# A change to a kernel

A Trainium2 kernel in raw Bass. Each change is traced through the code before it is run; then its result is given, and at the end why.

## The inputs

From the reference program:

~~~python
kernel_name = 'mk_macaron_d1_jaxref_r8_10a83b'
~~~

The reference program's inputs, by name, type and shape:

~~~text
L0_attn_x: float32 [16, 512, 128]
L0_attn_Wq: float32 [128, 128]
L0_attn_bq: float32 [128]
L0_attn_Wk: float32 [128, 128]
L0_attn_bk: float32 [128]
L0_attn_Wv: float32 [128, 128]
L0_attn_bv: float32 [128]
L0_attn_Wo: float32 [128, 128]
L0_attn_bo: float32 [128]
L0_attn_rel_emb: float32 [511, 8]
L0_ffn_ln_gamma: float32 [128]
L0_ffn_ln_beta: float32 [128]
L0_ffn_router_w: float32 [8, 128]
L0_ffn_gate_up_w: float32 [8, 768, 128]
L0_ffn_down_w: float32 [8, 128, 384]
L0_ffn_shared_gate_up_w: float32 [256, 128]
L0_ffn_shared_down_w: float32 [128, 128]
~~~

## The kernel

This version passes the check below. Parts that the changes do not touch are left out, as marked.

~~~python
from contextlib import ExitStack
import numpy as np
import concourse.bass as bass
from concourse import mybir
F32 = mybir.dt.float32
F32R = mybir.dt.float32r
BF16 = mybir.dt.bfloat16
I32 = mybir.dt.int32
U32 = mybir.dt.uint32
ALU = mybir.AluOpType
ACT = mybir.ActivationFunctionType
AX = mybir.AxisListType.X
P = 128
D = 128
B, L = 16, 512
TOK = B * L
NT = TOK // P
JT = L // P
NB = NT // JT
E, FF, SFF = 8, 384, 128
TOPK = 2
FC = FF // P
TR = 2 * P
REG = TOK + TR
ET = (TOPK * TOK) // TR + E - 1
DX = D + 1
NPAD = (TR // P) * E
SPARE = NPAD + (TR // P) * (ET - (TOPK * TOK) // TR)
EARLY = 4
NA = EARLY * TOPK * 8 * P // TR - E
JP = 2 * JT
H, HD = 16, 8
MAXLEN = 256
LN_EPS = 1e-5
A8 = 8
NQ = L // A8
GT = 16
NG = NQ // GT
RELW = L + NQ - 1
KEYS32 = L // 32
REC = 3 * L
RING = 3
NPAIR = 3
BANKS = 2 * NPAIR
NS = 4
AHEAD = 2
VAT = (5, 9, 13, 17)
XT = 14
NORM = (VAT[-1] - GT) // 2 + 2
class Sems:
    def __init__(self, nc, ctx, prefix):
        self.nc, self.ctx, self.prefix, self.made = nc, ctx, prefix, {}
    def __call__(self, name):
        if name not in self.made:
            self.made[name] = self.ctx.enter_context(self.nc.semaphore(f"{self.prefix}_{name}"))
        return self.made[name]
def wait(eng, *pairs):
    pairs = [(s, v) for s, v in pairs if not (isinstance(v, int) and v <= 0)]
    for _, v in pairs:
        if not isinstance(v, int):
            eng.compute_val(v)
    for s, v in pairs:
        eng.wait_ge(s, v)
class Step:
    def __init__(self, lap, r, u=4):
        self.i, self.r, self.u = lap, r, u
    def n(self, off=0):
        return self.i * self.u + (self.r + off)
    def slot(self, off=0, ring=4):
        return (self.r + off) % ring
    def lap(self, off=0, ring=4):
        return self.i * (self.u // ring) + (self.r + off) // ring
    def pairs(self, off):
        return self.i * 2 + ((self.r + off) // 2 + 1)
    def pair(self, off):
        return (self.r + off) // 2 % 2
    def on(self, off, count):
        return not isinstance(self.i, int) or 0 <= self.n(off) < count
def run_steps(eng, first, last, loop_from, loop_to, emit, u=4):
    for s in range(first, loop_from):
        emit(Step(s // u, s % u, u))
    with eng.Fori(loop_from // u, loop_to // u) as i:
        for r in range(u):
            emit(Step(i, r, u))
    for s in range(loop_to, last):
        emit(Step(s // u, s % u, u))
class Chain:
    def __init__(self, eng, sem, base=0):
        self.eng, self.sem, self.base, self.k = eng, sem, base, 0
    def __call__(self, ins):
        ins.then_inc(self.sem, 1)
        self.k += 1
    def hold(self, k=None):
        wait(self.eng, (self.sem, self.base + (self.k if k is None else k)))
def flat(ap):
    return ap.rearrange("p a b -> p (a b)")
def build(nc, T):
    with ExitStack() as top:
        def sb(ctx, name, shape, dt=F32):
            return ctx.enter_context(nc.sbuf_tensor(name, shape, dt))
        def ps(ctx, name, shape):
            return ctx.enter_context(nc.psum_tensor(name, shape, F32))
        def dram(name, shape):
            return nc.dram_tensor(name, shape, F32).ap()
        XR = sb(top, "residual", [P, NT, D])
# ... lines 106 to 114 left out
        K = dict(nc=nc, T=T, sb=sb, ps=ps, XR=XR, ident=ident, mhalf=mhalf, eps=eps, gam=gam, bet=bet, xd=xd, yd=yd,
                 rec=rec, otd=otd)
        for name, shape, dt in (("rT", [P, E], F32), ("w8", [P, E], F32), ("erow", [P, E], F32), ("sgT", [P, SFF], F32),
# ... lines 118 to 121 left out
                                ("wv", [P, D], F32), ("bq", [P, 1], F32), ("bk", [P, 1], F32), ("bv", [P, 1], F32),
                                ("relw", [P, RELW], F32), ("mask", [P, A8], F32), ("maskp", [P, A8], F32),
                                ("sel", [P, P], F32)):
            K[name] = sb(top, "c_" + name, shape, dt)
        K["batch0"] = sb(top, "c_batch0", [P, 7 * L])
        K["KT0"] = K["batch0"][:, 0:2 * L].rearrange("p (c n) -> p c n", c=2)
        K["QA0"], K["QB0"] = (K["batch0"][:, k * L:(k + 2) * L].rearrange("p (c a t) -> p c a t", c=2, a=A8) for k in (2, 4))
        K["VT0"] = K["batch0"][:, 6 * L:]
        K["Os"] = [sb(top, f"c_Os{q}", [P, L]) for q in range(4)]
        K["s_os"] = [top.enter_context(nc.semaphore(f"attn_in{q}")) for q in range(4)]
        K["s_in0"] = top.enter_context(nc.semaphore("qkv_in0"))
# ... lines 133 to 135 left out
def ffn(K, tag, last):
    nc, sb = K["nc"], K["sb"]
    with ExitStack() as c:
        R = dict(
            DD=sb(c, tag + "_pdiff", [P, NT]),
# ... lines 141 to 150 left out
def route(K, tag, R, add_attention):
    nc, T, sb, ps, XR, ident, gam, bet, mhalf, eps, xd, yd = (
        K[k] for k in ("nc", "T", "sb", "ps", "XR", "ident", "gam", "bet", "mhalf", "eps", "xd", "yd"))
# ... lines 154 to 158 left out
    NS = TR // P
    XR8, YR, FAR = 8, 16, 4
    WCH = E * 2 * FF // NB
    NR = 8
    with ExitStack() as c:
# ... lines 164 to 168 left out
        mv = sb(c, tag + "_mv", [P, NT, 2])
        rs = sb(c, tag + "_rs", [P, NT])
        vf = sb(c, tag + "_vf", [P, JP])
        half = sb(c, tag + "_half", [P, JP], I32)
# ... lines 173 to 180 left out
        M = [sb(c, f"{tag}_M{q}", [P, JP, E], BF16) for q in range(2)]
# ... lines 182 to 191 left out
        to = [sb(c, f"{xtag}_to{q}", [P, NS], U32) for q in range(YR)]
# ... lines 193 to 209 left out
        S = Sems(nc, c, tag)
# ... lines 211 to 217 left out
        if add_attention:
            s_os = K["s_os"]
            s_o, s_oa = S("oproj"), S("oadded")
        else:
            s_xa = [S(f"x_in{q}") for q in range(3)]
            s_late, s_w0 = S("late"), S("w_first")
        SX = Sems(nc, c, xtag)
# ... lines 225 to 228 left out
        KA, KC, KD, KE, KR = 8, JT, 18, 8, 12
        NW0, NW, NLATE = 4, 10, 11 + 2 * A8
        SC = 16 * TOPK * JT
        PAIRS = NB // 2
        pads = T["pads"].bitcast(F32)
        def tokens(k):
            return slice(JT * k, JT * k + JT)
        def pad(eng, e):
            row = eng.value_load(row0[0:1, e:e + 1], min_val=0, max_val=E * REG - TR)
            eng.dma_start(xd[bass.ds(row, TR), :], pads[TR * e:TR * e + TR, :]).then_inc(s_x, 16)
        def expert(eng, s, off):
            return eng.value_load(tab[0:1, 0, bass.ds(s.n(off), 1)], min_val=0, max_val=E - 1)
        block = c.enter_context(nc.Block())
        @block.sync
        def _(sp):
            def load_weights(k):
                wait(sp, (s_lo, k - 1))
                sp.dma_start(Wf[k % 2][:], T["WguT"][:, WCH * k:WCH * k + WCH]).then_inc(s_wf[k % 2], 16)
            def load_attention(k):
                wait(sp, (s_o, k - 3))
                sp.dma_start(Os[k % 4][:], K["otd"][k:k + 1, :, :].rearrange("a p n -> (a p) n")).then_inc(s_os[k % 4], 16)
            def load_late():
                for k, t in (("wo", "WoT"), ("bob", "bo"), ("wq", "WqT"), ("wk", "WkT"), ("wv", "WvT"), ("bq", "bq"),
                             ("bk", "bk"), ("bv", "bv"), ("mask", "maska"), ("maskp", "maskp"), ("sel", "sumsel")):
                    sp.dma_start(K[k][:], T[t]).then_inc(s_late, 16)
                for a in range(A8):
                    off = L - 1 - (NQ - 1) - NQ * a
                    for p0 in (a * HD, 64 + a * HD):
                        sp.dma_start(K["relw"][p0:p0 + HD, :], T["relT"][:, off:off + RELW]).then_inc(s_late, 16)
            def load_rows(s):
                q = s.slot()
                row = sp.value_load(tab[0:1, 1, bass.ds(s.n(), 1)], min_val=0, max_val=(E * REG + (SPARE - NPAD) * P) // TR - 1)
                wait(sp, (s_tx, s.n(1 - XR8)), (s_to, s.n(1 - XR8)), (s_ld[q], 16 * s.lap()))
                sp.dma_start(Xs[s.slot(0, XR8)], xd[bass.ds(row * TR, TR), :].rearrange("(g p) d -> p g d", p=P)
                             ).then_inc(s_ld[q], 16)
            if first:
                xv = T["x"].rearrange("(n p) d -> p n d", p=P)
                sp.dma_start(XR[:, 0:8, :], xv[:, 0:8, :]).then_inc(s_xa[0], 16)
                for k in range(2):
                    load_weights(k)
                sp.dma_start(XR[:, 8:24, :], xv[:, 8:24, :]).then_inc(s_xa[1], 16)
                sp.wait_ge(s_w, 16 * NW)
                sp.dma_start(XR[:, 24:64, :], xv[:, 24:64, :]).then_inc(s_xa[2], 16)
            else:
                for k in range(2):
                    load_weights(k)
            sp.dma_start(Wd[:], T["WdT"]).then_inc(s_wd, 16)
            for k in range(2, NB):
                load_weights(k)
                if first and k == NB // 2:
                    load_late()
                if add_attention and k + 2 < NB:
                    load_attention(k + 2)
            sp.wait_ge(s_tab, 2)
            for q in range(4):
                sp.wait_ge(s_sc[q], SC * (2 * EARLY // 4))
            for n in range(XR8):
                load_rows(Step(0, n, XR8))
            sp.dma_start(xd[E * REG:, :], pads[NPAD * P:, :]).then_inc(s_x, 16)
            sp.wait_ge(s_row, 1)
            for e in range(E):
                pad(sp, e)
            sp.wait_ge(s_wd, 16)
            if first:
                sp.wait_ge(s_late, 16 * NLATE)
            run_steps(sp, XR8, NA, XR8, NA, load_rows, XR8)
            sp.wait_ge(s_tab, 4)
            sp.wait_ge(s_x, 16 * (E + 1))
            for q in range(4):
                sp.wait_ge(s_sc[q], SC * (NB // 4))
            run_steps(sp, NA, ET, NA, ET // XR8 * XR8, load_rows, XR8)
        @block.gpsimd
        def _(pool):
            if first:
                pool.wait_ge(s_w, 16 * NW)
            for p in range(PAIRS):
                steps = (2 * p, 2 * p + 1)
                for s in steps:
                    wait(pool, (s_sc[s % 4], SC * (s // 4)))
                    for k in range(TOPK):
                        nc.gpsimd.tensor_copy(n0[k][s % NR][:, :, D].bitcast(U32), tid[:, k, tokens(s)]).then_inc(s_id, 1)
                wait(pool, (s_E, KE * (p + 1)))
                for s in steps:
                    wait(pool, (s_nb, s + 1), (s_id, TOPK * (s + 1)))
                    for j in range(JT):
                        for k in range(TOPK):
                            t = JT * s + j
                            pool.indirect_dma_start(xd, bass.IndirectOffsetOnAxis(idx[:, k, t:t + 1], 0),
                                                    n0[k][s % NR][:, j, :], None).then_inc(s_sc[s % 4], 16)
            for q in range(4):
                pool.wait_ge(s_sc[q], SC * (NB // 4))
            for n in range(ET):
                q, y = n % 4, n % YR
                wait(pool, (s_to, n + 1), (s_y, n + 1), (s_st[q], 16 * NS * (n // 4)))
                for g in range(NS):
                    pool.indirect_dma_start(yd, bass.IndirectOffsetOnAxis(to[y][:, g:g + 1], 0), Ys[y][:, g, :],
                                            None).then_inc(s_st[q], 16)
            for q in range(4):
                pool.wait_ge(s_st[q], 16 * NS * ((ET - q + 3) // 4))
        @block.vector
        def _(dve):
# ... lines 330 to 334 left out
            def bc(col):
                return col.unsqueeze(2).broadcast_to([P, JP, E])
            def residual(s):
                return XR[:, tokens(s), :]
            def add_attn(s):
                wait(dve, (s_o, s + 1))
                tt(residual(s), residual(s), psE[:], ALU.add).then_inc(s_oa, 1)
            def stats(s):
                if add_attention:
                    wait(dve, (s_oa, s + 1))
                elif s in (0, 2, 6):
                    dve.wait_ge(s_xa[(0, 2, 6).index(s)], 16)
                wait(dve, (s_A, KA * (s - 1)))
                for j in range(JT):
                    nc.vector.bn_stats(st[s % 2][:, j, :], XR[:, JT * s + j, :]).then_inc(s_A, 1)
            def aggr(s, j):
                wait(dve, (s_A, KA * s + JT))
                nc.vector.bn_aggr(mv[:, JT * s + j, :], st[s % 2][:, j, :]).then_inc(s_A, 1)
            def refine(p, i):
                ch = Chain(dve, s_rs, KR * p + i)
# ... lines 355 to 371 left out
            def normalize(s):
                wait(dve, (s_rs, KR * (s // 2 + 1)), (s_sc[s % 4], SC * ((s - NR) // 4 + 1)))
                for j in range(JT):
                    t = JT * s + j
                    ts(n0[0][s % NR][:, j, 0:D], XR[:, t, :], mv[:, t, 0:1], rs[:, t:t + 1], ALU.subtract, ALU.mult
                       ).then_inc(s_C, 1)
            def hidden(s):
                wait(dve, (s_sg, s + 1), (s_dn, s - 1))
                tt(h[s % 2][:], psU[:], sg[s % 2][:], ALU.mult).then_inc(s_h, 1)
            def shared(s):
                wait(dve, (s_dn, s + 1))
                stt(out=residual(s), in0=psY[:], scalar=0.5, in1=residual(s), op0=ALU.mult, op1=ALU.add
                    ).then_inc(s_add, 1)
            def low(s):
                w = slice(WCH * s, WCH * s + WCH)
                wait(dve, (s_hi, s + 1))
                tt(Wl[:, w], Wf[s % 2][:], Wh[:, w].bitcast(F32), ALU.subtract).then_inc(s_lo, 1)
# ... lines 389 to 406 left out
                def between():
                    if 0 < p and p + 1 < PAIRS and at[0] < KR:
                        refine(p + 1, at[0])
                        at[0] += 1
# ... lines 411 to 447 left out
            def counted(base):
                cv(tt(cnt[:], run[:], erow[:], ALU.subtract))
                cv.hold()
                cv(ts(ti[:, 0, :], cnt[:], float(base), None, ALU.add))
                cv.hold()
                cv(ts(ti[:, 1, :], ti[:, 0, :], TR.bit_length() - 1, None, ALU.logical_shift_right))
                cv.hold()
                cv(copy(tf[:], ti[:, 1, :]))
            def upto(of):
                cv.hold()
                cv(tt(m[:], lower[:], of[:].unsqueeze(1).broadcast_to([P, E, E]), ALU.mult))
                cv.hold()
                cv(reduce_sum(incl[:], m[:], AX))
            def reached(n):
                cv.hold()
                cv(tt(cm[:, 0:n, :], tau[:, 0:n].unsqueeze(2).broadcast_to([1, n, E]),
                      incl[0:1, :].unsqueeze(1).broadcast_to([1, n, E]), ALU.is_ge))
                cv.hold()
                cv(reduce_sum(tv[:, 0, 0:n], cm[:, 0:n, :], AX))
            def weighted(n, by):
                cv.hold()
                cv(tt(cm[:, 0:n, :], cm[:, 0:n, :], by[0:1, :].unsqueeze(1).broadcast_to([1, n, E]), ALU.mult))
                cv.hold()
                cv(reduce_sum(tv[:, 1, 0:n], cm[:, 0:n, :], AX))
# ... lines 472 to 526 left out
            def split(s, off):
                q, t = s.slot(off, 2), s.slot(off, YR)
                e = expert(dve, s, off)
                wait(dve, (s_xf, s.n(off + 1)), (x_gu, s.n(off - 1)))
                copy(Xh[q][:], Xf[q]).then_inc(s_hl, 1)
                copy(Th[q][:], Wh[:, bass.ds(e * (2 * FF), 2 * FF)].bitcast(F32)).then_inc(s_hl, 1)
                wait(dve, (s_hl, 3 * s.n(off) + 1))
                tt(Xl[q][:], Xf[q], Xh[q][:].bitcast(F32), ALU.subtract).then_inc(s_hl, 1)
                wait(dve, (s_ld[s.slot(off)], 16 * (s.lap(off) + 1)), (s_st[s.slot(off)], 16 * NS * s.lap(off - 12)))
                copy(to[t][:], Xs[s.slot(off, XR8)][:, :, D].bitcast(U32)).then_inc(s_to, 1)
            def tile(s):
# ... lines 538 to 544 left out
                if s.on(0, ET):
                    q = s.slot(0, 2)
                    wait(dve, (x_sg, 2 * s.n() + 1), (x_dn, s.n(-1)))
                    if isinstance(s.i, int) and s.n() == 0:
                        wait(dve, (s_h, NB), (s_dn, NB))
                    tt(xh[q][:, 0:2, :], psGU[q][2], xsg[q][:, 0:2, :], ALU.mult).then_inc(x_h, 1)
                    wait(dve, (x_sg, 2 * s.n(1)))
                    tt(xh[q][:, 2, :], psGU[q][1][:, 1, :], xsg[q][:, 2, :], ALU.mult).then_inc(x_h, 1)
            if first:
                cv(nc.vector.memset(zero[:], 0.0))
# ... lines 555 to 573 left out
            def next_stats(s, k):
                if add_attention:
                    add_attn(s)
                stats(s)
                low(k)
                for j in range(JT):
                    aggr(s, j)
            def best(p, ch):
                lg = psL[:, 0:JP * E].rearrange("p (j e) -> p j e", e=E)
                wait(dve, (s_lg, 2 * p + 2))
                ch(reduce_max(v[:, 0, :], lg, AX))
                if p > 0:
                    shared(2 * p - 1)
                ch.hold()
                ch(tt(z[:], lg, bc(v[:, 0, :]), ALU.subtract))
# ... lines 589 to 640 left out
        def _(act):
# ... lines 642 to 648 left out
            def transposed(s):
                wait(act, (s_tp, s + 1), (s_gu, s - 1))
                nc.scalar.activation(nT[s % 2][:], psT[s % 2][:], ACT.Identity, bias=bet[:], scale=gam[:]).then_inc(s_nT, 1)
            def high(s):
                act.wait_ge(s_wf[s % 2], 16 * (s // 2 + 1))
                nc.scalar.activation(Wh[:, WCH * s:WCH * s + WCH], Wf[s % 2][:], ACT.Copy).then_inc(s_hi, 1)
            def copy_rows(s):
                act.wait_ge(s_C, KC * (s + 1))
                nc.scalar.activation(n0[1][s % NR][:, :, 0:D], n0[0][s % NR][:, :, 0:D], ACT.Copy).then_inc(s_nb, 1)
            def gate(s):
                wait(act, (s_gu, s + 1), (s_h, s - 1))
                nc.scalar.activation(sg[s % 2][:], psG[:], ACT.Silu).then_inc(s_sg, 1)
# ... lines 661 to 676 left out
            def xf(s, off):
                wait(act, (s_tx, s.n(off + 1)), (s_hl, 3 * s.n(off - 1)))
                nc.scalar.activation(Xf[s.slot(off, 2)], bank[0][:, 0:TR], ACT.Identity, bias=bet[:], scale=gam[:]
                                     ).then_inc(s_xf, 1)
            def weights(s, off):
                e = expert(act, s, off)
                nc.scalar.activation(Tl[s.slot(off, 2)][:], Wl[:, bass.ds(e * (2 * FF), 2 * FF)].bitcast(F32),
                                     ACT.Copy).then_inc(s_wl, 1)
            xf(Step(0, 0, XR8), 0)
            act.wait_ge(s_tab, 2)
# ... lines 687 to 691 left out
            def emit(s):
                if s.on(1, ET):
                    xf(s, 1)
                if s.on(0, ET):
                    q = s.slot(0, 2)
                    wait(act, (x_gu, s.n(1)), (x_h, 2 * s.n(-1)))
                    nc.scalar.activation(xsg[q][:, 0:2, :], psGU[q][0], ACT.Silu).then_inc(x_sg, 1)
                    nc.scalar.activation(xsg[q][:, 2, :], psGU[q][1][:, 0, :], ACT.Silu).then_inc(x_sg, 1)
                if s.on(2, ET):
                    weights(s, 2)
# ... lines 702 to 708 left out
        def _(pe):
            def keep_busy(count):
                for _ in range(count):
                    nc.tensor.matmul(psL[:, P:L], zero[:, 0:P], zero[:], start=True, stop=True, skip_group_check=True)
# ... lines 713 to 716 left out
            def transposes(s):
                wait(pe, (s_C, KC * (s + 1)), (s_nT, s - 1))
                for j in range(JT):
                    t = nc.tensor.transpose(psT[s % 2][:, j * P:(j + 1) * P], n0[0][s % NR][:, j, 0:D], ident[:])
                t.then_inc(s_tp, 1)
            def logits(s):
                wait(pe, (s_nT, s + 1), (s_D, KD * (s // 2 - 1) + 2 if s >= 2 else 0))
                for j in range(JT):
                    at = (s % 2 * JT + j) * E
                    t = nc.tensor.matmul(psL[:, at:at + E], nT[s % 2][:, j * P:(j + 1) * P], rT[:],
                                         start=True, stop=True)
                t.then_inc(s_lg, 1)
            def gate_up(s):
                wait(pe, (s_sg, s), (s_h, s))
                nc.tensor.matmul(psG[:], sgT[:], nT[s % 2][:], start=True, stop=True)
                nc.tensor.matmul(psU[:], suT[:], nT[s % 2][:], start=True, stop=True).then_inc(s_gu, 1)
            def down(s):
                wait(pe, (s_h, s + 1), (s_add, s))
                for j in range(JT):
                    t = nc.tensor.matmul(psY[:, j, :], h[s % 2][:, j * P:(j + 1) * P], sdT[:], start=True, stop=True)
                t.then_inc(s_dn, 1)
            def ranks(p):
                mk = M[p % 2]
                if p == 0 and first:
                    pe.wait_ge(s_v, 3)
                wait(pe, (s_D, KD * (p + 1)), (s_E, KE * p))
                nc.tensor.matmul(psR[:, 0:JP * E], trib[:], flat(mk[:]), start=True, stop=False, skip_group_check=True)
                for j in range(JP):
                    r = nc.tensor.matmul(psR[:, (j + 1) * E:(JP + 1) * E], onesb[:],
                                         mk[:, j:j + 1, :].broadcast_to([P, JP - j, E]), start=False,
                                         stop=j == JP - 1, skip_group_check=True)
                r.then_inc(s_rk, 1)
            def oproj(s):
                wait(pe, (s_os[s % 4], 16 * (s // 4 + 1)), (s_oa, s))
                for j in range(JT):
                    t = nc.tensor.matmul(psE[:, j, :], Os[s % 4][:, j * P:(j + 1) * P], wo[:], start=True, stop=True)
                t.then_inc(s_o, 1)
            def tx(s, off):
                q = s.slot(off)
                wait(pe, (s_ld[q], 16 * (s.lap(off) + 1)), (s_xf, s.n(off)))
                if isinstance(s.i, int) and s.n(off) == 0:
                    pe.wait_ge(s_nT, NB)
                for g in range(NS):
                    m = nc.tensor.transpose(psX[:, g, :], Xs[s.slot(off, XR8)][:, g, 0:D], ident[:])
                m.then_inc(s_tx, 1)
            def wait_busy(p):
                wait(pe, (s_D, KD * p + 2))
                keep_busy(8)
                wait(pe, (s_ex, p + 1))
                keep_busy(8)
                wait(pe, (s_D, KD * p + 10))
                keep_busy(8)
# ... lines 769 to 771 left out
            for p in range(PAIRS):
# ... lines 773 to 791 left out
                down(a)
                if more and a + 4 < NB:
                    oproj(a + 4)
                keep_busy(10)
# ... lines 796 to 799 left out
            def emit(s):
                if s.on(1, ET):
                    tx(s, 1)
                if s.on(0, ET):
                    q = s.slot(0, 2)
                    if isinstance(s.i, int) and s.n() == 1:
                        wait(pe, (s_sg, NB), (s_h, NB))
                        if add_attention:
# ... lines 808 to 817 left out
                if s.on(-1, ET):
                    q = s.slot(-1, 2)
                    e = expert(pe, s, -1)
                    if isinstance(s.i, int) and s.n() == 1:
                        pe.wait_ge(s_add, NB)
                    wait(pe, (x_h, 2 * s.n()), (s_y, s.n(-1)))
                    for k in range(FC):
                        w = Wd[:, bass.ds(e * FC + k, 1), :].rearrange("p o n -> p (o n)")
                        for g in range(NS):
                            m = nc.tensor.matmul(xY[:, g, :], xh[q][:, k, g * P:(g + 1) * P], w,
                                                 start=k == 0 and g == 0, stop=k == FC - 1 and g == NS - 1,
                                                 skip_group_check=True)
                    m.then_inc(x_dn, 1)
# ... lines 831 to 834 left out
def load_batch(sp, K, b, tiles, sem, which):
    KT, QA, QB, VT = tiles
    rec = K["rec"]
    def halves(at):
        return rec[b, :, at:at + L].rearrange("(c p) n -> p c n", c=2)
    qa = QA[:].rearrange("p c a t -> p c (a t)")
    qb = QB[:].rearrange("p c h t -> p (c h) t")
    for k in which:
# ... lines 843 to 846 left out
        elif k == 3:
            sp.dma_start(qa[64:128, :, 0:L - 1], halves(0)[:, :, 1:L]).then_inc(sem, 16)
        elif k < 4 + 2 * A8:
            a = (k - 4) // 2
            p0 = a * HD
# ... lines 852 to 858 left out
def combine(K, tag, R, last):
    nc, T, sb, ps, XR, ident, mhalf, eps, yd, rec = (
        K[k] for k in ("nc", "T", "sb", "ps", "XR", "ident", "mhalf", "eps", "yd", "rec"))
    G1, G2 = R["G1"], R["G2"]
    tag = tag + "c"
    with ExitStack() as c:
        Y = [sb(c, f"{tag}_Y{q}", [P, TOPK, JT, D]) for q in range(4)]
        S = Sems(nc, c, tag)
# ... lines 867 to 869 left out
        KC, KA = 2 * JT, 2 * JT
        if not last:
# ... lines 872 to 877 left out
            ve = sb(c, tag + "_ve", [P, JT])
            rs = [sb(c, f"{tag}_rs{q}", [P, JT]) for q in range(4)]
            xn = [sb(c, f"{tag}_xn{q}", [P, JT, D]) for q in range(2)]
            xT = sb(c, tag + "_xT", [P, L])
# ... lines 882 to 888 left out
        def _(sp):
            yv = yd[0:TOPK * TOK, :].rearrange("(k n p) d -> p k n d", k=TOPK, p=P)
            def load(s, off):
                q = s.slot(off)
                wait(sp, (s_cb, KC * s.n(off - 3)))
                for k in range(TOPK):
                    sp.dma_start(Y[q][:, k, :, :], yv[:, k, bass.ds(JT * s.n(off), JT), :]).then_inc(s_ga[q], 16)
            for k in range(2):
                load(Step(0, k), 0)
            def emit(s):
                if s.on(2, NB):
                    load(s, 2)
                if last and s.on(-1, NB):
                    wait(sp, (s_cb, KC * s.n()))
                    ov = T["out"].rearrange("(n p) d -> p n d", p=P)[:, bass.ds(JT * s.n(-1), JT), :]
                    sp.dma_start(ov, XR[:, bass.ds(JT * s.n(-1), JT), :]).then_inc(s_st[s.slot(-1)], 16)
                if not last and s.on(-3, NB):
                    q, b = s.slot(-3), s.n(-3)
                    wait(sp, (s_f, 3 * s.n(-2)), (s_r, s.n(-2)))
                    sp.dma_start(rec[bass.ds(b, 1), :, :].rearrange("a p n -> (a p) n"), rc[q][:]
                                 ).then_inc(s_st[q], 16)
            run_steps(sp, 0, NB - 4, 4, NB - 4, emit)
            for n in range(NB - 4, NB + 3):
                emit(Step(n // 4, n % 4))
                if not last and n < NB:
                    if n == NB - 4:
                        sp.wait_ge(s_st[0], 16)
                    load_batch(sp, K, 0, (K["KT0"], K["QA0"], K["QB0"], K["VT0"]), K["s_in0"], range(n % 4, 21, 4))
            for q in range(4):
                sp.wait_ge(s_st[q], 16 * (NB // 4))
        @block.gpsimd
        def _(pool):
            if last:
                return
            def emit(s):
                if s.on(-1, NB):
                    q = s.slot(-1)
                    wait(pool, (s_A, KA * s.n()))
                    nc.gpsimd.tensor_tensor(ve[:], mv[q][:, :, 1], eps[:], ALU.add).then_inc(s_rs, 1)
                    wait(pool, (s_rs, 2 * s.n(-1) + 1), (s_C, JT * s.n(-3)))
                    nc.gpsimd.tensor_tensor(rs[q][:], ve[:], mhalf[:], ALU.pow).then_inc(s_rs, 1)
            run_steps(pool, 0, NB + 1, 4, NB, emit)
        @block.vector
        def _(dve):
            def emit(s):
                if s.on(-1, NB):
                    q = s.slot(-1)
                    wait(dve, (s_ga[q], 16 * TOPK * (s.lap(-1) + 1)))
                    for k, gate in ((0, G1), (1, G2)):
                        for j in range(JT):
                            t = JT * s.n(-1) + j
                            x = XR[:, bass.ds(t, 1), :].rearrange("p o d -> p (o d)")
                            nc.vector.scalar_tensor_tensor(out=x, in0=Y[q][:, k, j, :], scalar=gate[:, bass.ds(t, 1)],
                                                           in1=x, op0=ALU.mult, op1=ALU.add).then_inc(s_cb, 1)
                        wait(dve, (s_cb, KC * s.n(-1) + JT * (k + 1)))
                if last:
                    return
                if s.on(-1, NB):
                    wait(dve, (s_A, KA * s.n(-1)))
                if s.on(-2, NB):
                    q = s.slot(-2)
                    wait(dve, (s_rs, 2 * s.n(-1)), (s_tp, s.n(-3)))
                    for j in range(JT):
                        nc.vector.tensor_scalar(xn[s.slot(-2, 2)][:, j, :],
                                                flat(XR[:, bass.ds(JT * s.n(-2) + j, 1), :]),
                                                mv[q][:, j, 0:1], rs[q][:, j:j + 1], ALU.subtract, ALU.mult
                                                ).then_inc(s_C, 1)
                if s.on(-1, NB):
                    for j in range(JT):
                        nc.vector.bn_stats(st[:, j, :], flat(XR[:, bass.ds(JT * s.n(-1) + j, 1), :])).then_inc(s_A, 1)
                    wait(dve, (s_A, KA * s.n(-1) + JT))
                if s.on(-3, NB):
                    q, q2 = s.slot(-3), s.slot(-3, 2)
                    wait(dve, (s_f, 3 * s.n(-2)), (s_st[q], 16 * s.lap(-3)))
                    nc.vector.transpose(rc[q][:, 2 * L:3 * L], Vf[q2][:]).then_inc(s_r, 1)
                if s.on(-1, NB):
                    for j in range(JT):
                        nc.vector.bn_aggr(mv[s.slot(-1)][:, j, :], st[:, j, :]).then_inc(s_A, 1)
            run_steps(dve, 0, NB + 3, 8, NB, emit)
        if last:
            return
        @block.scalar
        def _(act):
            nc.scalar.activation(bks[:], bk[:], ACT.Copy, scale=isq).then_inc(s_bk, 1)
            act.wait_ge(s_bk, 1)
            def emit(s):
                if s.on(-2, NB):
                    q2 = s.slot(-2, 2)
                    wait(act, (s_tp, s.n(-1)), (s_mm, 3 * s.n(-2)))
                    nc.scalar.activation(xT[:], psT[:], ACT.Copy).then_inc(s_xT, 1)
                    q = s.slot(-2)
                    wait(act, (s_r, s.n(-3)), (s_st[q], 16 * s.lap(-2)))
                    r = rc[q]
                    for n, (dst, bias, scale) in enumerate(((r[:, 0:L], bq, 1.0), (r[:, L:2 * L], bks, isq),
                                                            (Vf[q2][:], bv, 1.0))):
                        wait(act, (s_mm, 3 * s.n(-2) + n + 1))
                        nc.scalar.activation(dst, psQ[n][:], ACT.Identity, bias=bias[:], scale=scale
                                             ).then_inc(s_f, 1)
            run_steps(act, 0, NB + 2, 4, NB, emit)
        @block.tensor
        def _(pe):
            def emit(s):
                if s.on(-2, NB):
                    wait(pe, (s_C, JT * s.n(-1)), (s_xT, s.n(-2)))
                    for j in range(JT):
                        m = nc.tensor.transpose(psT[:, j * P:(j + 1) * P], xn[s.slot(-2, 2)][:, j, :], ident[:])
                    m.then_inc(s_tp, 1)
                    wait(pe, (s_xT, s.n(-1)), (s_f, 3 * s.n(-2)))
                    for n, w in enumerate((wq, wk, wv)):
                        nc.tensor.matmul(psQ[n][:], w[:], xT[:], start=True, stop=True).then_inc(s_mm, 1)
            run_steps(pe, 0, NB + 2, 4, NB, emit)
def attention(K):
    nc, T, sb, ps, rec, otd = (K[k] for k in ("nc", "T", "sb", "ps", "rec", "otd"))
    with ExitStack() as c:
        R, mask, maskp, sel, bob, XR = (K[k] for k in ("relw", "mask", "maskp", "sel", "bob", "XR"))
        KT = [K["KT0"]] + [sb(c, f"keys{s}", [P, 2, L]) for s in range(1, RING)]
        QA = [K["QA0"]] + [sb(c, f"queries_by_head{s}", [P, 2, A8, NQ]) for s in range(1, RING)]
        QB = [K["QB0"]] + [sb(c, f"queries_by_row{s}", [P, 2, A8, NQ]) for s in range(1, RING)]
        VT = [K["VT0"]] + [sb(c, f"values{s}", [P, L]) for s in range(1, RING)]
        SK = [sb(c, f"stat_keys{s}", [P, 2, A8, A8]) for s in range(NS)]
        SR = [sb(c, f"stat_rel{s}", [P, 2, A8, A8]) for s in range(NS)]
        nmx = [sb(c, f"neg_max{s}", [P, 2]) for s in range(NPAIR)]
        Pr = [sb(c, f"probs{s}", [P, 2, L]) for s in range(NPAIR)]
        PT = [sb(c, f"probs_T{s}", [P, KEYS32, GT, 4, A8]) for s in range(2)]
        W = [sb(c, f"values_diag{s}", [P, 4, KEYS32, 4, HD]) for s in range(2)]
        rs = sb(c, "row_sum", [P, 2, GT])
        rr = sb(c, "row_recip", [P, 2, GT])
        X = [sb(c, f"recip_spread{s}", [P, GT, A8]) for s in range(2)]
        ri = sb(c, "recip_out", [P, GT, A8])
        OT = [sb(c, f"attn_out{s}", [P, A8, NQ]) for s in range(RING)]
        psS = [ps(c, f"ps_scores{s}", [P, 2, L]) for s in range(NPAIR)]
        psV = [ps(c, f"ps_values{s}", [P, 2, GT, A8]) for s in range(2)]
        S = Sems(nc, c, "att")
        (s_ex, s_qk, s_sc, s_mx, s_p, s_tr, s_wz, s_we, s_pv, s_rr, s_x, s_ri, s_o) = (
            S(x) for x in ("expanded", "qk", "scores", "max", "probs", "transposed", "wzero",
                           "wexp", "pv", "recip", "spread", "recip_out", "out"))
        s_ot = S("out_st")
        s_in = [K["s_in0"]] + [S(f"qkv_in{s}") for s in range(1, RING)]
        NIN = 16 * (2 * A8 + 5)
        block = c.enter_context(nc.Block())
        @block.sync
        def _(sp):
            def load(b):
                q = b % RING
                load_batch(sp, K, b, (KT[q], QA[q], QB[q], VT[q]), s_in[q], range(2 * A8 + 5))
            for b in range(1, RING):
                load(b)
            for b in range(1, B + 1):
                q = (b - 1) % RING
                sp.wait_ge(s_o, b * NG)
                sp.dma_start(otd[b - 1], OT[q][:].rearrange("p a t -> p (a t)")).then_inc(s_ot, 16)
                sp.wait_ge(s_ot, 16 * b)
                if b == B - 4:
                    for k in range(4):
                        sp.dma_start(K["Os"][k][:], otd[k]).then_inc(K["s_os"][k], 16)
                if b + 2 < B:
                    sp.wait_ge(s_sc, b * NQ)
                    sp.wait_ge(s_ex, b * NQ)
                    sp.wait_ge(s_we, 4 * b)
                    load(b + 2)
        @block.gpsimd
        def _(pool):
            mk = mask[:].unsqueeze(2).broadcast_to([P, A8, A8]).unsqueeze(1).broadcast_to([P, 2, A8, A8])
            mr = mask[:].unsqueeze(1).broadcast_to([P, A8, A8]).unsqueeze(1).broadcast_to([P, 2, A8, A8])
            mq = maskp[:].unsqueeze(1).broadcast_to([P, GT, A8])
            def spread(G):
                pool.wait_ge(s_rr, G + 1)
                wait(pool, (s_pv, G - 1))
                nc.gpsimd.tensor_tensor(X[G % 2][:], rr[:, G % 2, :].unsqueeze(2).broadcast_to([P, GT, A8]), mq, ALU.mult
                                        ).then_inc(s_x, 1)
            for b in range(B):
                q = b % RING
                pool.wait_ge(s_in[q], NIN * (b // RING + 1))
                for t in range(0, NQ, 2):
                    u = (b * NQ + t) // 2
                    if u >= NS:
                        pool.wait_ge(s_sc, 2 * (u - NS) + 2)
                    qk = QA[q][:, :, :, t].unsqueeze(2).broadcast_to([P, 2, A8, A8])
                    nc.gpsimd.tensor_tensor(SK[u % NS][:], qk, mk, ALU.mult).then_inc(s_ex, 1)
                    qr = QB[q][:, :, :, t].unsqueeze(3).broadcast_to([P, 2, A8, A8])
                    nc.gpsimd.tensor_tensor(SR[u % NS][:], qr, mr, ALU.mult).then_inc(s_ex, 1)
                    G = (b * NQ + t) // GT - 1
                    if t % GT == XT and G >= 0:
                        spread(G)
                    if t == NQ // 2:
                        x = XR[:, JT * b:JT * b + JT, :]
                        nc.gpsimd.tensor_tensor(x, x, bob[:].unsqueeze(1).broadcast_to([P, JT, D]), ALU.add)
            spread(B * NG - 1)
        @block.tensor
        def _(pe):
            def values(G, part):
                if part == 0:
                    pe.wait_ge(s_tr, (G + 1) * (GT // 2))
                    wait(pe, (s_o, G - 1))
                    pe.wait_ge(s_we, 4 * (G // NG + 1))
                each = KEYS32 // len(VAT)
                w = W[G // NG % 2]
                for r in range(part * each, (part + 1) * each):
                    for hh in range(4):
                        nc.tensor.matmul(psV[G % 2][32 * hh:32 * hh + 32, 0, :, :].rearrange("p t a -> p (t a)"),
                                         w[:, hh, r, :, :].rearrange("p k d -> p (k d)"), PT[G % 2][:, r, :, hh, :],
                                         start=(r == 0), stop=(r == KEYS32 - 1))
                if part == len(VAT) - 1:
                    pe.wait_ge(s_x, G + 1)
                    for hh in range(4):
                        m = nc.tensor.matmul(psV[G % 2][32 * hh:32 * hh + 32, 1, :, :].rearrange("p t a -> p (t a)"),
                                             sel[:, 32 * hh:32 * hh + 32],
                                             X[G % 2][:].rearrange("p t a -> p (t a)"), start=True, stop=True)
                    m.then_inc(s_pv, 1)
            def keys_part(n, h):
                b, q = n // NQ, n // NQ % RING
                if h == 0:
                    if n % NQ == 0:
                        pe.wait_ge(s_in[q], NIN * (b // RING + 1))
                    if n % 2 == 0:
                        pe.wait_ge(s_ex, n + 2)
                    wait(pe, (s_p, n - BANKS + 1))
                out = psS[n // 2 % NPAIR][64 * h:64 * h + 64, n % 2, :]
                p = slice(64 * (n % 2), 64 * (n % 2) + 64)
# ... lines 1108 to 1111 left out
            def rel_part(n, h):
                w0 = NQ - 1 - n % NQ
                if h == 0:
                    pe.wait_ge(s_qk, n + 1)
                out = psS[n // 2 % NPAIR][64 * h:64 * h + 64, n % 2, :]
                p = slice(64 - 64 * (n % 2), 128 - 64 * (n % 2))
                m = nc.tensor.matmul(out, SR[n // 2 % NS][p, h, :, :].rearrange("p h a -> p (h a)"),
                                     R[p, w0:w0 + L], start=False, stop=True)
                if h == 1:
                    m.then_inc(s_sc, 1)
# ... lines 1122 to 1124 left out
            for n in range(B * NQ):
# ... lines 1126 to 1129 left out
                        keys_part(n + AHEAD, h)
                    if n % 2 == 0:
                        rel_part(n, h)
                for part, at in enumerate(VAT):
                    if (n - at) % GT == 0 and (n - at) // GT >= 1:
                        values((n - at) // GT - 1, part)
            for G in range(B * NG - 2, B * NG):
                for part, at in enumerate(VAT):
                    if (G + 1) * GT + at >= B * NQ:
                        values(G, part)
        @block.vector
        def _(dve):
            for w in W:
                nc.vector.memset(w[:], 0.0).then_inc(s_wz, 1)
            def transpose(U):
                G, pair = U // (GT // 2), U % (GT // 2)
                dve.wait_ge(s_p, 2 * U + 2)
                if pair == 0:
                    wait(dve, (s_pv, G - 1))
                nc.vector.transpose(PT[G % 2][:, :, 2 * pair:2 * pair + 2, :, :].rearrange("p r i h a -> p r (i h a)"),
                                    Pr[U % NPAIR][:].rearrange("p i (r x) -> p r i x", x=32)).then_inc(s_tr, 1)
            def recip(G):
                dve.wait_ge(s_p, GT * (G + 1))
                nc.vector.reciprocal(rr[:, G % 2, :], rs[:, G % 2, :]).then_inc(s_rr, 1)
            def norm(G):
                b, g = G // NG, G % NG
                dve.wait_ge(s_ri, G + 1)
                nc.vector.tensor_tensor(OT[b % RING][:, :, g * GT:(g + 1) * GT].rearrange("p a t -> p t a"), psV[G % 2][:, 0, :, :],
                                        ri[:], ALU.mult).then_inc(s_o, 1)
            for U in range(B * NQ // 2):
                G, pair = U // (GT // 2) - 1, U % (GT // 2)
                dve.wait_ge(s_sc, 2 * U + 2)
                wait(dve, (s_p, 2 * U + 2 - BANKS))
                nc.vector.reduce_max(nmx[U % NPAIR][:], psS[U % NPAIR][:], AX, negate=True).then_inc(s_mx, 1)
                if U >= 1:
                    transpose(U - 1)
                if pair == 0 and G >= 0:
                    recip(G)
                if pair == NORM and G >= 1:
                    norm(G - 1)
            transpose(B * NQ // 2 - 1)
            recip(B * NG - 1)
            norm(B * NG - 2)
            norm(B * NG - 1)
        @block.scalar
        def _(act):
            def spread_out(G):
                wait(act, (s_o, G))
                act.wait_ge(s_pv, G + 1)
                nc.scalar.activation(ri[:], psV[G % 2][:, 1, :, :], ACT.Copy).then_inc(s_ri, 1)
            for n in range(B * NQ):
                b, U, G, tt = n // NQ, n // 2, n // GT, n % GT
                s = U % NPAIR
                if n % 2 == 0:
                    act.wait_ge(s_mx, U + 1)
                    wait(act, (s_tr, U + 1 - NPAIR))
                if tt == 0:
                    wait(act, (s_rr, G - 1))
                nc.scalar.activation(Pr[s][:, n % 2, :], psS[s][:, n % 2, :], ACT.Exp, bias=nmx[s][:, n % 2:n % 2 + 1],
                                     accum_out=rs[:, G % 2, tt:tt + 1]).then_inc(s_p, 1)
                if tt == 2 * NORM - 2 and G >= 2:
                    spread_out(G - 2)
                k = n % NQ
                if 0 <= k < 4:
                    q = b % RING
                    act.wait_ge(s_wz, 2)
                    wait(act, (s_pv, (b - 1) * NG))
                    act.wait_ge(s_in[q], NIN * (b // RING + 1))
                    p = slice(32 * k, 32 * k + 32)
                    src = VT[q][p, :].rearrange("p (r hh d) -> p hh r d", hh=4, d=HD)
                    nc.scalar.activation(W[b % 2][p, :, :, k, :], src, ACT.Copy).then_inc(s_we, 1)
            spread_out(B * NG - 2)
            spread_out(B * NG - 1)
_F = np.float32
def kernel(**inputs):
    import concourse.bacc as _bacc
    from concourse.bass_utils import run_bass_kernel_spmd as _run
    a = {k[3:]: np.asarray(v) for k, v in inputs.items()}
    gu, dn = a["ffn_gate_up_w"], a["ffn_down_w"]
    sgu, sdn = a["ffn_shared_gate_up_w"], a["ffn_shared_down_w"]
    rel = a["attn_rel_emb"]
    rel = np.concatenate([rel[MAXLEN - 1:], rel, np.repeat(rel[-1:], L - 1 - (MAXLEN - 1), axis=0)])
    arrays = {
        "x": a["attn_x"].reshape(TOK, D),
        "ident": np.eye(P, dtype=_F),
        "w8": np.broadcast_to(np.arange(E, 0, -1, dtype=_F), (P, E)),
        "maska": np.concatenate([np.kron(np.eye(A8, dtype=_F), np.ones((HD, 1), _F))] * 2),
        "maskp": np.tile(np.eye(A8, dtype=_F), (H, 1)),
        "sumsel": np.einsum("kK,hH,ad->khaHKd", np.eye(4, dtype=_F), np.eye(4, dtype=_F), np.ones((A8, HD), _F)).reshape(P, P),
        "gamma": a["ffn_ln_gamma"].reshape(D, 1),
        "beta": a["ffn_ln_beta"].reshape(D, 1),
# ... lines 1221 to 1240 left out
    T = {k[3:]: nc.dram_tensor(k, v.shape, U32 if v.dtype == np.uint32 else F32, kind="ExternalInput").ap()
         for k, v in arrays.items()}
    T["out"] = nc.dram_tensor("out", (TOK, D), F32, kind="ExternalOutput").ap()
# ... lines 1244 to 1247 left out
~~~

## The check

Each version is built for the chip and then run in the instruction-level simulator with its race detector on. The run must end, and the outputs must be finite and agree with the reference within bounds. A version can fail by a data race, a semaphore race, a deadlock, NaN or inf, wrong values, a read of memory that it has not written, or a refusal by the build. The simulator fills memory that was never written with NaN and refuses most reads of bytes that still belong to an earlier tile.

## Change 1, to the kernel above

~~~diff
--- before.py
+++ after.py
@@ -46,6 +46,7 @@
 AHEAD = 2
 VAT = (5, 9, 13, 17)
 XT = 14
+XN = 12
 NORM = (VAT[-1] - GT) // 2 + 2
 class Sems:
     def __init__(self, nc, ctx, prefix):
@@ -1013,16 +1014,17 @@
         W = [sb(c, f"values_diag{s}", [P, 4, KEYS32, 4, HD]) for s in range(2)]
         rs = sb(c, "row_sum", [P, 2, GT])
         rr = sb(c, "row_recip", [P, 2, GT])
+        minus = sb(c, "minus_one", [P, GT])
         X = [sb(c, f"recip_spread{s}", [P, GT, A8]) for s in range(2)]
-        ri = sb(c, "recip_out", [P, GT, A8])
+        ri = sb(c, "out_recip", [P, 2, GT, A8])
         OT = [sb(c, f"attn_out{s}", [P, A8, NQ]) for s in range(RING)]
         psS = [ps(c, f"ps_scores{s}", [P, 2, L]) for s in range(NPAIR)]
         psV = [ps(c, f"ps_values{s}", [P, 2, GT, A8]) for s in range(2)]
         S = Sems(nc, c, "att")
         (s_ex, s_qk, s_sc, s_mx, s_p, s_tr, s_wz, s_we, s_pv, s_rr, s_x, s_ri, s_o) = (
             S(x) for x in ("expanded", "qk", "scores", "max", "probs", "transposed", "wzero",
-                           "wexp", "pv", "recip", "spread", "recip_out", "out"))
-        s_ot = S("out_st")
+                           "wexp", "pv", "recip", "spread", "out_copied", "out"))
+        s_ot, s_mo = S("out_st"), S("minus_one")
         s_in = [K["s_in0"]] + [S(f"qkv_in{s}") for s in range(1, RING)]
         NIN = 16 * (2 * A8 + 5)
         block = c.enter_context(nc.Block())
@@ -1051,11 +1053,22 @@
             mk = mask[:].unsqueeze(2).broadcast_to([P, A8, A8]).unsqueeze(1).broadcast_to([P, 2, A8, A8])
             mr = mask[:].unsqueeze(1).broadcast_to([P, A8, A8]).unsqueeze(1).broadcast_to([P, 2, A8, A8])
             mq = maskp[:].unsqueeze(1).broadcast_to([P, GT, A8])
+            nc.gpsimd.memset(minus[:], -1.0).then_inc(s_mo, 1)
+            pool.wait_ge(s_mo, 1)
             def spread(G):
+                pool.wait_ge(s_p, GT * (G + 1))
+                wait(pool, (s_pv, G - 1))
+                nc.gpsimd.tensor_tensor(rr[:, G % 2, :], rs[:, G % 2, :], minus[:], ALU.pow).then_inc(s_rr, 1)
                 pool.wait_ge(s_rr, G + 1)
-                wait(pool, (s_pv, G - 1))
                 nc.gpsimd.tensor_tensor(X[G % 2][:], rr[:, G % 2, :].unsqueeze(2).broadcast_to([P, GT, A8]), mq, ALU.mult
                                         ).then_inc(s_x, 1)
+            def norm(G):
+                b, g = G // NG, G % NG
+                pool.wait_ge(s_ri, G + 1)
+                if b >= RING:
+                    pool.wait_ge(s_ot, 16 * (b - RING + 1))
+                nc.gpsimd.tensor_tensor(OT[b % RING][:, :, g * GT:(g + 1) * GT].rearrange("p a t -> p t a"), ri[:, 0, :, :],
+                                        ri[:, 1, :, :], ALU.mult).then_inc(s_o, 1)
             for b in range(B):
                 q = b % RING
                 pool.wait_ge(s_in[q], NIN * (b // RING + 1))
@@ -1070,16 +1083,20 @@
                     G = (b * NQ + t) // GT - 1
                     if t % GT == XT and G >= 0:
                         spread(G)
+                    if t % GT == XN and G >= 1:
+                        norm(G - 1)
                     if t == NQ // 2:
                         x = XR[:, JT * b:JT * b + JT, :]
                         nc.gpsimd.tensor_tensor(x, x, bob[:].unsqueeze(1).broadcast_to([P, JT, D]), ALU.add)
             spread(B * NG - 1)
+            norm(B * NG - 2)
+            norm(B * NG - 1)
         @block.tensor
         def _(pe):
             def values(G, part):
                 if part == 0:
                     pe.wait_ge(s_tr, (G + 1) * (GT // 2))
-                    wait(pe, (s_o, G - 1))
+                    wait(pe, (s_ri, G - 1))
                     pe.wait_ge(s_we, 4 * (G // NG + 1))
                 each = KEYS32 // len(VAT)
                 w = W[G // NG % 2]
@@ -1148,35 +1165,19 @@
                     wait(dve, (s_pv, G - 1))
                 nc.vector.transpose(PT[G % 2][:, :, 2 * pair:2 * pair + 2, :, :].rearrange("p r i h a -> p r (i h a)"),
                                     Pr[U % NPAIR][:].rearrange("p i (r x) -> p r i x", x=32)).then_inc(s_tr, 1)
-            def recip(G):
-                dve.wait_ge(s_p, GT * (G + 1))
-                nc.vector.reciprocal(rr[:, G % 2, :], rs[:, G % 2, :]).then_inc(s_rr, 1)
-            def norm(G):
-                b, g = G // NG, G % NG
-                dve.wait_ge(s_ri, G + 1)
-                nc.vector.tensor_tensor(OT[b % RING][:, :, g * GT:(g + 1) * GT].rearrange("p a t -> p t a"), psV[G % 2][:, 0, :, :],
-                                        ri[:], ALU.mult).then_inc(s_o, 1)
             for U in range(B * NQ // 2):
-                G, pair = U // (GT // 2) - 1, U % (GT // 2)
                 dve.wait_ge(s_sc, 2 * U + 2)
                 wait(dve, (s_p, 2 * U + 2 - BANKS))
                 nc.vector.reduce_max(nmx[U % NPAIR][:], psS[U % NPAIR][:], AX, negate=True).then_inc(s_mx, 1)
                 if U >= 1:
                     transpose(U - 1)
-                if pair == 0 and G >= 0:
-                    recip(G)
-                if pair == NORM and G >= 1:
-                    norm(G - 1)
             transpose(B * NQ // 2 - 1)
-            recip(B * NG - 1)
-            norm(B * NG - 2)
-            norm(B * NG - 1)
         @block.scalar
         def _(act):
             def spread_out(G):
                 wait(act, (s_o, G))
                 act.wait_ge(s_pv, G + 1)
-                nc.scalar.activation(ri[:], psV[G % 2][:, 1, :, :], ACT.Copy).then_inc(s_ri, 1)
+                nc.scalar.activation(ri[:], psV[G % 2][:], ACT.Copy).then_inc(s_ri, 1)
             for n in range(B * NQ):
                 b, U, G, tt = n // NQ, n // 2, n // GT, n % GT
                 s = U % NPAIR
~~~

### Trace

1. Hunks in order.
 - Constant `XN = 12`.
 - New `minus` [P,16]. `ri` grows to [P,2,GT,A8]. `s_ri` and `ri` get new names, and `s_mo` is new.
 - Pool gains a memset of `minus`, a `pow` inside `spread`, and `norm`, called at `t % GT == XN` and twice at the tail.
 - PE `values` waits on `s_ri` instead of `s_o`.
 - DVE loses `recip` and `norm`.
 - ACT copies all of `psV[G % 2]` into `ri`.

2. Space and names. Growth is 64 bytes for `minus` and 512 for `ri` per partition. The printed large tensors are `PT` 64 KiB, `XR` 32, keys, queries and values 28, `W` 16, `batch0` 14, `Pr` 12, `Os` 8, `OT` 6 and `SK`+`SR` 4. With the constants that is roughly 195 KiB against about 208 usable. Some allocations are in left-out lines, but the growth is only 576 bytes. The tensor `minus_one` and the semaphore `att_minus_one` do not share a name.

3. Operand legality. Can Pool run the new instructions? The `pow` reads `rs` and `minus` and writes `rr`, all SBUF fp32; `combine` already issues `tensor_tensor(..., ALU.pow)` on gpsimd. `norm` reads `ri[:, 0]` and `ri[:, 1]`, both SBUF, and writes `OT` through a `p t a` view with partition in dim 0. The Trainium skill (PSUM page) bars GpSimd from PSUM. The old operand `psV[G % 2][:, 0, :, :]` would have been illegal, and ACT's copy replaces it. That copy has [P,2,16,8] on both sides, 256 fp32 per partition, within one 2 KiB bank.

4. Values. `rs**-1` equals the old reciprocal. Each row sum includes the maximum's exp, so it is at least 1, and neither zero nor NaN arises. `ri[:,0]` holds the weighted values and `ri[:,1]` the spread reciprocals, the same product as before. `minus` is written before use: `pool.wait_ge(s_mo, 1)` follows the memset.

5. `rs` and `rr`. Does `pow` read `rs` too early or get overwritten? It waits `s_p >= 16*(G+1)`, all sixteen accumulators of group G. ACT refills slot G%2 at `tt == 0` after `s_rr >= G-1`, which is `pow(G-2)` done. For `rr`, the X instruction waits `s_rr >= G+1`, which covers read-after-write. For write-after-read, `pow(G)` overwrites what `X(G-2)` read. It waits `s_pv >= G-1`, and the last part of `values(G-2)` waited `s_x >= G-1`, so X(G-2) had completed. The same wait, now placed earlier, also guards `X[G % 2]`.

6. `ri`, one buffer. ACT's `spread_out(G)` waits `s_o >= G`, so norm(G-1) has finished reading. It also waits `s_pv >= G+1`, so both halves of group G are complete; `m.then_inc(s_pv, 1)` sits on the last matmul, and PE matmuls complete in order. Pool's norm waits `s_ri >= G+1`. Each side is closed.

7. `psV` reuse. DVE no longer reads it, so ACT is its only reader. `values(G,0)` waits `s_ri >= G-1`, meaning spread_out(G-2) has read both halves of bank G%2. For G=2 this is `s_ri >= 1`; for G=0 and 1 the wait drops out and the bank is fresh. ACT reads bank G%2 while PE may write the other tensor; the old code already left such a pair unordered (DVE norm(G) against values(G+1)). Six of eight banks go to `psS`, two remain for `psV`. If the two `psV` tensors shared a bank, the unchanged ACT read against PE would have collided too, and the kernel passed.

8. `OT`. Slot b%3 is rewritten by batch b after the DMA of batch b-3. Norm waits `s_ot >= 16*(b-2)`: for b=3 it is 16, the store of `otd[0]`. SP waits `s_ot >= 16*b` after every store, so only one store is outstanding on that semaphore, and 16 cannot be reached by partial counts of two DMAs. SP's `s_o >= b*NG` is now fed by Pool alone, in group order, on engine completion.

9. Deadlock, first trips. Let N be Pool's query index.
 - `spread(0)` is at N=30. It needs `s_p >= 16`, and Pool has issued up to `s_ex = 32`. ACT n=15 needs scores of n=15; PE prefetches keys two ahead, needing at most about `s_ex` 18 to 20.
 - PE meets values(0,0) at n=21, needing `s_tr >= 8`, with no `s_ri` wait; values(0,3) at n=33 needs `s_x >= 1`, from N=30.
 - ACT n=32 waits `s_rr >= 1`, also from N=30. spread_out(0) is at n=34 (`2*NORM-2 = 2`).
 - norm(0) is at N=44, where `s_ex` is already 46. PE at n=34 or 35 needs keys 36 or 37, so `s_ex >= 38`. The circle does not close.

10. Middle trip, general G. norm(G-1) at N=16(G+1)+12 needs spread_out(G-1) at ACT n=16(G+1)+2, which needs PE's values(G-1,3) at n=16(G+1)+1 and `s_o >= G-1`, issued at N=16G+12. values(G-1,3) needs `s_x >= G` from N=16G+14. Each lies behind Pool's position. Pool's `s_sc >= 2(u-NS)+2` at that N is 16(G+1)+6, already consistent. PE's `s_ri >= G-1` at n=16(G+1)+5 wants ACT n=16G+2, which is earlier. Left-out PE lines keep the printed lookahead of `AHEAD`, and nothing unseen is assumed beyond that.

11. Loads. load(b+2) now needs norm(4b-1), at Pool N=64b+28, while Pool needs that load at 64(b+2). For b=1 these are 92 and 192. The store wait for b=3 comes at N=236, while batch 0's store needs only N=92.

12. Last trip. norm(61) is at N=1020, spread(62) at 1022. After the loop spread(63) waits `s_p >= 1024` and `s_pv >= 62`; PE's tail does values(62,3) with `s_x >= 63`, then values(63) with `s_ri >= 62` and `s_x >= 64`. ACT's tail: spread_out(62) needs `s_o >= 62` and `s_pv >= 63`; norm(62) follows, then spread_out(63) needs `s_o >= 63`, then norm(63). The chain ends and SP reaches `s_o >= 64`.

13. Removed DVE waits. `recip` waited `s_p` and `norm` waited `s_ri`. The remaining DVE accesses have their own waits: `nmx` by `s_p >= 2U-4`, `psS` by `s_sc >= 2U+2`, `Pr` by `s_p >= 2U+2`, `PT` by `s_pv >= G-1`. None rested on the removed ones. Increments also stay single-sourced: `s_rr` and `s_o` moved entirely to Pool.

14. Weighing. No fault found. The riskiest new access is ACT's refill of the single `ri` while Pool may read it; `wait(act, (s_o, G))` closes it. Next is Pool's write to `OT`, closed by the `s_ot` wait. The forecast is that the version passes.

Verdict before the run: it passes the check (chance of passing: 91 in 100).

### Result

The version passed the check. It also gave the right result on a Trainium2 chip.

## Why change 1 passed

A near version failed with a semaphore race:

~~~text
SemaphoreRace: Pool (I-9511) waits for semaphore $184 att_wzero >= 1, which can be met by Pool (I-9509) (incremented it to 1) and also by DVE (I-22849) (incremented it to 2), DVE (I-22850) (incremented it to 3): on hardware the wait may pass after either.
~~~

From that version to this one:

~~~diff
--- before.py
+++ after.py
@@ -1025,5 +1025,5 @@
             S(x) for x in ("expanded", "qk", "scores", "max", "probs", "transposed", "wzero",
                            "wexp", "pv", "recip", "spread", "out_copied", "out"))
-        s_ot = S("out_st")
+        s_ot, s_mo = S("out_st"), S("minus_one")
         s_in = [K["s_in0"]] + [S(f"qkv_in{s}") for s in range(1, RING)]
         NIN = 16 * (2 * A8 + 5)
@@ -1054,6 +1054,6 @@
             mr = mask[:].unsqueeze(1).broadcast_to([P, A8, A8]).unsqueeze(1).broadcast_to([P, 2, A8, A8])
             mq = maskp[:].unsqueeze(1).broadcast_to([P, GT, A8])
-            nc.gpsimd.memset(minus[:], -1.0).then_inc(s_wz, 1)
-            pool.wait_ge(s_wz, 1)
+            nc.gpsimd.memset(minus[:], -1.0).then_inc(s_mo, 1)
+            pool.wait_ge(s_mo, 1)
             def spread(G):
                 pool.wait_ge(s_p, GT * (G + 1))
@@ -1194,5 +1194,5 @@
                 if 0 <= k < 4:
                     q = b % RING
-                    act.wait_ge(s_wz, 3)
+                    act.wait_ge(s_wz, 2)
                     wait(act, (s_pv, (b - 1) * NG))
                     act.wait_ge(s_in[q], NIN * (b // RING + 1))
~~~

The place closest to breaking is the new constant `minus`, which Pool writes and later reads in `pow`. The code puts a wait between the memset and that read, and the wait must be one that no increment ordered neither after the wait nor after the memset's can meet in place of the memset's. In this version `nc.gpsimd.memset(minus[:], -1.0).then_inc(s_mo, 1)` and `pool.wait_ge(s_mo, 1)` use a semaphore with that single increment, so passing the wait means that `minus` is written.

The near version put the memset on `s_wz`, which DVE also raises once for each of the two `W` memsets. Its message says so: the wait for `att_wzero >= 1` "can be met by Pool (I-9509)" and also by DVE I-22849 and I-22850. Pool could then go on after a DVE memset with `minus` not yet known to be written. The rule comes from the message: a wait that different, unordered increments can meet is refused. ACT's wait for 3 there needed all three increments; here `act.wait_ge(s_wz, 2)` again counts only the two `W` memsets.

The other new traffic is ordered too: `wait(act, (s_o, G))` guards the single `ri`, `wait(pe, (s_ri, G - 1))` guards `psV`, and `pool.wait_ge(s_ot, 16 * (b - RING + 1))` guards `OT`.

The trace in hindsight. The forecast was right. Step 4 closes the memset with `pool.wait_ge(s_mo, 1)`, and step 13 adds "Increments also stay single-sourced", though it names only `s_rr` and `s_o`; that `s_mo` has one source was not spelled out. Steps 5 to 8 close the buffers. Step 9 holds in "where `s_ex` is already 46": norm(0) follows the two increments of the trip t = 44, so 2 × 23 = 46 are issued by then. Step 7's words "the unchanged ACT read" are loose: the change widens that read from half of `psV[G % 2]` to all of it, though the argument about a shared bank holds for the old read as well. Step 2's total and step 10's lookahead rested partly on left-out lines. The result settles the doubts over space, deadlock and the legality of `pow`.

To carry over. When a change adds an initialising write with its own wait, check that no other engine's unordered increments can meet that wait on the same semaphore.
